# A change to a kernel

A Trainium2 kernel in raw Bass. Each change is traced through the code before it is run; then its result is given, and at the end why.

## The inputs

From the reference program:

~~~python
kernel_name = 'mk_vit_tower_d1_tok_img256_r4_666a66'
~~~

The reference program's inputs, by name, type and shape:

~~~text
x: float32 [8, 64, 56, 56]
L0_tok_W1: float32 [576, 64]
L0_tok_b1: float32 [64]
L0_tok_W2: float32 [64, 576]
L0_tok_b2: float32 [576]
L0_tok_W3: float32 [576, 64]
L0_tok_b3: float32 [64]
L0_attn_nu_log: float32 [128]
L0_attn_theta_log: float32 [128]
L0_attn_gamma_log: float32 [128]
L0_attn_B_re: float32 [128, 64]
L0_attn_B_im: float32 [128, 64]
L0_attn_C_re: float32 [64, 128]
L0_attn_C_im: float32 [64, 128]
L0_attn_D: float32 [64, 64]
L0_ffn_Wr: float32 [64, 8]
L0_ffn_br: float32 [8]
L0_ffn_W1: float32 [8, 64, 64]
L0_ffn_b1: float32 [8, 64]
L0_ffn_g1: float32 [8, 64]
L0_ffn_be1: float32 [8, 64]
L0_ffn_m1: float32 [8, 64]
L0_ffn_v1: float32 [8, 64]
L0_ffn_W2: float32 [8, 64, 64]
L0_ffn_b2: float32 [8, 64]
L0_ffn_g2: float32 [8, 64]
L0_ffn_be2: float32 [8, 64]
L0_ffn_m2: float32 [8, 64]
L0_ffn_v2: float32 [8, 64]
L0_ffn_Wo: float32 [8, 64, 64]
L0_ffn_bo: float32 [8, 64]
~~~

## The kernel

This version passes the check below. Parts that the changes do not touch are left out, as marked.

~~~python
from contextlib import ExitStack
import concourse.bass as bass
from concourse import mybir
F32 = mybir.dt.float32
F32R = mybir.dt.float32r
I32 = mybir.dt.int32
ALU = mybir.AluOpType
ACT = mybir.ActivationFunctionType
AX_X = mybir.AxisListType.X
NB, C, HH, WW = 8, 64, 56, 56
PAIRS = HH // 2
TOK = NB * WW
TAPS = 9
NS = 128
T = 4
J = WW // T
BJ = NB * J
CH = 2 * J
NE = 8
NQ = NE // 2
LN_EPS = 1e-5
BN_EPS = 1e-3
FULL = 6
LAST = 5
GBANKS = 4
TURN_BACK_AT = 1
FILLS = 20
S_TILES = [("s", k) for k in range(9)]
L_TILES = [("l1", 0), ("l1", 1)]
# ... lines 30 to 33 left out
G_TILES = S_TILES + L_TILES
NG = len(G_TILES)
LAG = {"s": 1, "l1": 4, "l2": 4}
PER = {"s": 9, "l1": 8, "l2": 8}
CONST_AT = {"ident": (128, 0, 128), "center": (128, 128, 128), "emask": (32, 256, 8), "ehalf": (32, 264, 128),
            "pmask": (32, 392, 2), "dup8": (8, 394, 32)}
CONST_COLUMNS = 426
def valid(step):
    return not isinstance(step, int) or 0 <= step < PAIRS
def g_bank(parity, idx):
    return (NG * parity + idx) % GBANKS
def g_previous(it, parity, idx):
    bank, back, i = g_bank(parity, idx), 0, idx - 1
    while back < 3:
        while i >= 0:
            kind, k = G_TILES[i]
            if g_bank((parity + back) % 2, i) == bank and valid(it - back - LAG[kind]):
                return kind, k, it - back - LAG[kind]
            i -= 1
        back, i = back + 1, NG - 1
    return None
def drive(eng, body, before=None):
    for it in range(FULL):
        if before and it in before:
            before[it]()
        body(it, it % 2)
    with eng.Fori(0, (PAIRS - FULL) // 2) as i:
        for k in range(2):
            body(2 * i + (FULL + k), (FULL + k) % 2)
    for it in range(PAIRS, PAIRS + LAST + 1):
        body(it, it % 2)
def after(eng, sem, step, per=1, n=None):
    if valid(step):
        eng.wait_ge(sem, per * step + (per if n is None else n))
def middle(ap, axis, n):
    v = ap.unsqueeze(axis)
    shape = list(v.shape)
    shape[axis] = n
    return v.broadcast_to(shape)
def build(nc, d, out):
    with ExitStack() as ctx:
        def sb(name, shape, dt=F32):
            return ctx.enter_context(nc.sbuf_tensor(name, shape, dt))
        def sem(name):
            return ctx.enter_context(nc.semaphore(name))
        bank = [ctx.enter_context(nc.psum_tensor(f"bank{i}", [128, 512], F32)) for i in range(8)]
        B_HO, B_FY, B_T, B_M = 4, 5, 6, 7
        consts = sb("consts", [128, CONST_COLUMNS])
        def constant(name):
            rows, at, columns = CONST_AT[name]
            return consts[0:rows, at:at + columns]
        ident, center, emask, ehalf, pmask, dup8 = (constant(n) for n in CONST_AT)
        ehalf_r = sb("ehalf_r", [32, 128], F32R)
        w_conv = sb("w_conv", [128, 4, 128])
        w_convC = sb("w_convC", [128, 2, C])
        w_conv_hi = sb("w_conv_hi", [128, 3, 128], F32R)
        w_conv_lo = sb("w_conv_lo", [128, 3, 128], F32R)
        b1col = sb("b1col", [128, 1])
        w2raw = sb("w2raw", [128, C * TAPS])
        w_gate = sb("w_gate", [128, 8, 128])
        w_gate_hi = sb("w_gate_hi", [128, 8, 128], F32R)
        w_gate_lo = sb("w_gate_lo", [128, 8, 128], F32R)
        w_gateB = sb("w_gateB", [128, 128])
        b2raw = sb("b2raw", [128, TAPS])
        b2col = sb("b2col", [128, 9])
        w_mixA = sb("w_mixA", [128, 8, C])
        w_mixB = sb("w_mixB", [128, 128])
        b3col = sb("b3col", [128, 1])
        logs = sb("logs", [128, 3])
        exps = sb("exps", [128, 3])
        mags = sb("mags", [128, 2])
        ang = sb("ang", [128, 4, 2])
        trig = sb("trig", [128, 2])
        lam = sb("lam", [128, 3, T + 1])
        rot = sb("rot", [128, 2, CH + 2])
        stepper = sb("stepper", [128, 3, 7])
        nturn = sb("nturn", [128, 1])
        powers = sb("powers", [128, 3, 16])
        small = sb("small", [128, 32])
        small_i = sb("small_i", [128, 4], I32)
        b_raw = sb("b_raw", [128, 2, 2, C])
        g_in = sb("g_in", [128, T, 2, 128])
        w_in_hi = sb("w_in_hi", [128, 2, T, NS], F32R)
        w_in_lo = sb("w_in_lo", [128, 2, T, NS], F32R)
        c_raw = sb("c_raw", [C, 2, NS])
        d_raw = sb("d_raw", [C, 2, C])
        ct = sb("ct", [128, 3, C])
        w_st = sb("w_st", [128, 2, T, C])
# ... lines 122 to 132 left out
        w_l2 = sb("w_l2", [128, NQ, 128])
        w_l3 = sb("w_l3", [128, NQ, C])
        c1col = sb("c1col", [128, NQ])
        nc2col = sb("nc2col", [128, NQ])
        c2m = sb("c2m", [128, NQ, 32])
        bo_raw = sb("bo_raw", [8, C])
        w_cst = sb("w_cst", [32, 128])
        wr_raw = sb("wr_raw", [128, NE])
        w_rt = sb("w_rt", [128, 16])
        br_row = sb("br_row", [1, 2, NE])
        ones_row = sb("ones_row", [1, 128])
        halfpow = sb("halfpow", [112, 8])
        xa = sb("xa", [128, 2, NB, WW + 2])
# ... lines 146 to 168 left out
        h2 = sb("h2", [128, 2, TOK])
        fsum = sb("fsum", [128, WW])
        lmax = sb("lmax", [WW, 2])
        lsub = sb("lsub", [WW, 16])
        lexp = sb("lexp", [WW, 16])
        lsum = sb("lsum", [WW, 2])
        lrec = sb("lrec", [WW, 2])
        wfull = sb("wfull", [WW, 16])
        wtok = sb("wtok", [128, 32])
        wmask = sb("wmask", [32, 8, WW], F32R)
        wts = sb("wts", [32, WW])
        csts = sb("csts", [128, WW])
        h2c = sb("h2c", [128, TOK])
        wbs = sb("wbs", [128, 8, WW])
        z1 = sb("z1", [128, 4, TOK])
        z2 = sb("z2", [128, 4, TOK])
        fin = sb("fin", [128, TOK])
        ostage = sb("ostage", [BJ, 2, 2, T * C])
        (consts_in, tok_in, ssm_in, ffn_in, pads_zeroed, gate_assembled, tok_high, tok_weights, exps_ready, angles_ready, trig_ready, g_ready,
         win_turned, ct_turned, ct_ready, lag_made, ssm_weights, bnvar_ready, bnpow_ready,
         pcol_made, adiag_ready, arow_made, c2m_ready, cst_made, ffn_weights, dve_chain, x_split, xlo_ready,
         h1hi_ready, h1s_ready, wfull_ready, whi_ready, csts_ready, h2c_ready) = [sem(n) for n in (
             "consts_in", "tok_in", "ssm_in", "ffn_in", "pads_zeroed", "gate_assembled", "tok_high", "tok_weights", "exps_ready", "angles_ready", "trig_ready",
             "g_ready", "win_turned", "ct_turned", "ct_ready", "lag_made", "ssm_weights",
             "bnvar_ready", "bnpow_ready", "pcol_made", "adiag_ready", "arow_made", "c2m_ready", "cst_made", "ffn_weights", "dve_chain",
             "x_split", "xlo_ready", "h1hi_ready", "h1s_ready", "wfull_ready", "whi_ready", "csts_ready", "h2c_ready")]
        x_in = [sem("x_in0"), sem("x_in1")]
        stored = [sem("stored0"), sem("stored1")]
        (conv_done, h1_ready, s_done, gate_ready, gated_ready, mix_part, h_ready,
         ft_done, sq_ready, ssum_ready, var_ready, rstd_ready, xnt_ready, bt_done, xn_ready,
         u_done, m_ready, uin_ready, carry_a, carry_b, carry_ready, z_ready, n_ready, st_ready, y_done, h2_ready,
         fsum_ready, rt_done, lmax_ready, lsub_ready, lexp_ready, lsum_ready, lrec_ready, wtok_ready, wt_done, wmask_ready,
         wts_ready, wb_done, wbs_ready, l1_done, z1_ready, l2_done, z2_ready, l3_part, fin_ready,
         ot_done, out_ready) = [sem(n) for n in (
             "conv_done", "h1_ready", "s_done", "gate_ready", "gated_ready", "mix_part", "h_ready",
             "ft_done", "sq_ready", "ssum_ready", "var_ready", "rstd_ready", "xnt_ready", "bt_done", "xn_ready",
             "u_done", "m_ready", "uin_ready", "carry_a", "carry_b", "carry_ready", "z_ready", "n_ready", "st_ready", "y_done",
             "h2_ready", "fsum_ready", "rt_done", "lmax_ready", "lsub_ready", "lexp_ready", "lsum_ready", "lrec_ready", "wtok_ready",
             "wt_done", "wmask_ready", "wts_ready", "wb_done", "wbs_ready", "l1_done", "z1_ready", "l2_done",
             "z2_ready", "l3_part", "fin_ready", "ot_done", "out_ready")]
        ft_done = [ft_done, sem("ft_done2")]
        sq_ready = [sq_ready, sem("sq_ready2")]
        ssum_ready = [ssum_ready, sem("ssum_ready2")]
        var_ready = [var_ready, sem("var_ready2")]
        rstd_ready = [rstd_ready, sem("rstd_ready2")]
        xnt_ready = [xnt_ready, sem("xnt_ready2")]
        bt_done = [bt_done, sem("bt_done2")]
        xn_ready = [xn_ready, sem("xn_ready2")]
        xhi_ready = [sem("xhi_ready"), sem("xhi_ready2")]
        x_rows = d["x"].rearrange("b c (p q) w -> q p c b w", q=2)
        o_rows = out.rearrange("b (p q j t) c -> q p b j (t c)", q=2, j=J, t=T)
        w1v = d["L0_tok_W1"].rearrange("(c ki kj) n -> c ki kj n", ki=3, kj=3)
        w3v = d["L0_tok_W3"].rearrange("(c ki kj) n -> c ki kj n", ki=3, kj=3)
        halves = (slice(0, 64), slice(64, 128))
        other = (halves[1], halves[0])
        def gate_input(k, r):
            if k < 6:
                return xa[:, r, :, k // 2:k // 2 + WW]
            return xc[:, k - 6, r] if k < 8 else xb[:, r]
        loads = {"consts": 1, "tok": 28, "ssm": 0, "ffn": 0}
        block = ctx.enter_context(nc.Block())
        def x_arrived(eng, s, q):
            eng.wait_ge(x_in[q], 64 * s + (128 - 64 * q))
        @block.sync
        def _(sp):
            def load_x(s, q):
                if not valid(s):
                    return
                if not (isinstance(s, int) and s < 2):
                    after(sp, conv_done, s - 2)
                    after(sp, gated_ready, s - 2, 9)
                below = xz_view() if isinstance(s, int) and s == PAIRS - 1 else x_rows[0][s + 1]
                above = xz_view() if isinstance(s, int) and s == 0 else x_rows[1][s - 1]
                for half in range(2):
                    sp.dma_start(xa[halves[half], q, :, 1:WW + 1], x_rows[half][s]).then_inc(x_in[q], 16)
                    sp.dma_start(xb[halves[half], q, :, 0:WW - 1], (below, above)[half][:, :, 1:WW]).then_inc(x_in[q], 16)
                for par, row in ((0, above), (1, below)):
                    sp.dma_start(xc[0:64, par, q, :, 1:WW], row[:, :, 0:WW - 1]).then_inc(x_in[q], 16)
                    sp.dma_start(xc[64:128, par, q], row).then_inc(x_in[q], 16)
            def xz_view():
                return d["zeros"].rearrange("c (b w) -> c b w", b=NB)
            def ld(group, dst, src):
                loads[group] += 1
                sp.dma_start(dst, src).then_inc({"ssm": ssm_in, "ffn": ffn_in}[group], 16)
            for k, n in enumerate(("nu_log", "theta_log", "gamma_log")):
                ld("ssm", logs[:, k:k + 1], d[f"L0_attn_{n}"].rearrange("(c k) -> c k", k=1))
            for k, n in enumerate(("re", "im")):
                ld("ssm", c_raw[:, k, :], d[f"L0_attn_C_{n}"])
                for hf in range(2):
                    ld("ssm", b_raw[:, k, hf, :], d[f"L0_attn_B_{n}"])
            for k in range(2):
                ld("ssm", d_raw[:, k, :], d["L0_attn_D"])
            for s in range(2):
                load_x(s, s)
            for k, n in enumerate(("b1", "m1", "be1", "b2", "m2", "be2", "g1", "g2", "v1", "v2")):
                ld("ffn", praw[NQ * k:NQ * k + NQ, :], d[f"L0_ffn_{n}"].rearrange("(q e) h -> q (e h)", e=2))
            for hf in halves:
                ld("ffn", w_l1[hf, :].rearrange("p (e h) -> p e h", e=NE), d["L0_ffn_W1"].rearrange("e d h -> d e h"))
                ld("ffn", wr_raw[hf, :], d["L0_ffn_Wr"])
            w2v = d["L0_ffn_W2"].rearrange("(q e) h k -> e h q k", e=2)
            wov = d["L0_ffn_Wo"].rearrange("(q e) h k -> e h q k", e=2)
            for e in range(2):
                ld("ffn", w_l2[halves[e], :, halves[e]], w2v[e])
                ld("ffn", w_l3[halves[e]], wov[e])
            ld("ffn", bo_raw[:], d["L0_ffn_bo"])
            for k in range(2):
                ld("ffn", br_row[:, k, :], d["L0_ffn_br"].rearrange("(o e) -> o e", o=1))
            def store(s, q):
                if valid(s):
                    after(sp, out_ready, s)
                    for par in range(2):
                        sp.dma_start(o_rows[par][s], ostage[:, q, par, :]).then_inc(stored[q], 16)
            def body_io(it, q):
                s = it + 1
                if not isinstance(s, int) or s >= 2:
                    load_x(s, (q + 1) % 2)
                store(it - 5, (q + 1) % 2)
            for it in range(FULL):
                body_io(it, it % 2)
            with sp.Fori(0, (PAIRS - FULL) // 2 - 1) as i:
                for k in range(2):
                    body_io(2 * i + (FULL + k), (FULL + k) % 2)
            for it in range(PAIRS - 2, PAIRS + LAST + 1):
                body_io(it, it % 2)
            for q in range(2):
                sp.wait_ge(stored[q], 16 * PAIRS)
        @block.gpsimd
        def _(pool):
            fills = [(xa[:, :, :, 0:1], 0.0), (xa[:, :, :, WW + 1:WW + 2], 0.0), (xb[:, :, :, WW - 1:WW], 0.0),
# ... lines 298 to 301 left out
                     (u[:], 0.0), (halfpow[:], -0.5), (bnhalf[:], -0.5)]
            assert len(fills) == FILLS
            for k, (tile, value) in enumerate(fills):
                nc.gpsimd.memset(tile, value).then_inc(pads_zeroed, 1)
                pool.wait_ge(pads_zeroed, k + 1)
            pool.wait_ge(tok_in, 16 * loads["tok"])
            nc.gpsimd.tensor_scalar(w_mixB[:], w_mixB[:], 0.5, None, ALU.mult).then_inc(tok_weights, 1)
            nc.gpsimd.tensor_scalar(w_mixA[:], w_mixA[:], 0.5, None, ALU.mult).then_inc(tok_weights, 1)
            pool.wait_ge(tok_high, 1)
            nc.gpsimd.tensor_tensor(w_conv_lo[:], w_conv[:, 0:3], w_conv_hi[:].bitcast(F32), ALU.subtract)\
                .then_inc(tok_weights, 1)
            nc.gpsimd.tensor_tensor(w_gate_lo[:], w_gate[:], w_gate_hi[:].bitcast(F32), ALU.subtract)\
                .then_inc(tok_weights, 1)
            def batch_norms():
                pool.wait_ge(bnvar_ready, 1)
                nc.gpsimd.tensor_tensor(acol[:].rearrange("p a q -> p (a q)"),
                                        acol[:].rearrange("p a q -> p (a q)"), bnhalf[:], ALU.pow).then_inc(bnpow_ready, 1)
            def body(it, q):
# ... lines 320 to 336 left out
                    after(pool, n_ready, b, 2)
                    after(pool, y_done, b - 1)
                    nc.gpsimd.tensor_tensor(xst[:, 0:NB], n_cos[:, 0:NB], n_sin[:, NB:], ALU.subtract).then_inc(st_ready, 1)
                    nc.gpsimd.tensor_tensor(xst[:, NB:], n_cos[:, NB:], n_sin[:, 0:NB], ALU.add).then_inc(st_ready, 1)
                if valid(dd):
                    after(pool, csts_ready, dd)
                    after(pool, h2_ready, dd)
                    after(pool, fin_ready, dd - 1)
                    nc.gpsimd.tensor_tensor(h2c[:].rearrange("p (b w) -> p b w", b=NB),
                                            h2[:, q, :].rearrange("p (b w) -> p b w", b=NB), middle(csts[:], 1, NB),
                                            ALU.add).then_inc(h2c_ready, 1)
            drive(pool, body, {3: batch_norms})
        @block.scalar
        def _(act):
            tok_loads = []
            def ld(dst, src):
                tok_loads.append(act.dma_start(dst, src).then_inc(tok_in, 16))
            act.dma_start(consts[:], d["consts"]).then_inc(consts_in, 16)
            for hf in halves:
                ld(w2raw[hf, :], d["L0_tok_W2"])
                ld(b2raw[hf, :], d["L0_tok_b2"].rearrange("(c k) -> c k", k=TAPS))
                ld(b1col[hf, :], d["L0_tok_b1"].rearrange("(c k) -> c k", k=1))
            for half, col, ki in ((0, 0, 1), (0, 1, 0), (1, 0, 2), (1, 1, 1)):
                ld(w_conv[halves[half], 0:3, halves[col]], w1v[:, ki])
                ld(w_mixA[:, 0:6].rearrange("p (kj k) n -> p k kj n", k=2)[halves[half], col], w3v[:, ki])
            for par, ki in ((0, 0), (1, 2)):
                for kj in range(2):
                    ld(w_convC[halves[kj], par], w1v[:, ki, kj])
                    ld(w_mixA[halves[kj], 6 + par], w3v[:, ki, kj])
                ld(w_conv[other[par], 3, halves[par]], w1v[:, ki, 2])
                ld(w_mixB[other[par], halves[par]], w3v[:, ki, 2])
            for hf in halves:
                ld(b3col[hf, :], d["L0_tok_b3"].rearrange("(c k) -> c k", k=1))
            assert len(tok_loads) == loads["tok"]
            act.wait_ge(pads_zeroed, FILLS)
            act.wait_ge(tok_in, 16 * loads["tok"])
            w2t = w2raw[:].rearrange("p (c ki kj) -> p ki kj c", ki=3, kj=3)
            b2t = b2raw[:].rearrange("p (ki kj) -> p ki kj", ki=3)
            wg = w_gate[:, 0:6].rearrange("p (kj k) n -> p k kj n", k=2)
            b2o = b2col[:, 0:6].rearrange("p (kj k) -> p k kj", k=2)
            for par, col, ki in ((0, 0, 1), (0, 1, 2), (1, 0, 0), (1, 1, 1)):
                nc.scalar.copy(wg[:, par, :, halves[col]], w2t[:, ki])
                nc.scalar.activation(b2o[halves[col], par], b2t[halves[col], ki], ACT.Copy, scale=0.5)
            for par, ki in ((0, 0), (1, 2)):
                for kj in range(2):
                    nc.scalar.copy(w_gate[:, 6 + par, halves[kj]], w2t[:, ki, kj])
                    nc.scalar.activation(b2col[halves[kj], 6 + par:7 + par], b2t[halves[kj], ki, kj:kj + 1], ACT.Copy,
                                         scale=0.5)
                nc.scalar.activation(b2col[other[par], 8:9], b2t[other[par], ki, 2:3], ACT.Copy, scale=0.5)
                nc.scalar.copy(w_gateB[halves[par], other[par]], w2t[halves[par], ki, 2]).then_inc(gate_assembled, 1)
            act.wait_ge(gate_assembled, 2)
            nc.scalar.copy(w_conv_hi[:], w_conv[:, 0:3])
            nc.scalar.copy(w_gate_hi[:], w_gate[:]).then_inc(tok_high, 1)
            act.wait_ge(angles_ready, 1)
            nc.scalar.activation(trig[:], ang[:, 3, :], ACT.Sin).then_inc(trig_ready, 1)
            def square(ln, s, q):
                if valid(s):
                    after(act, ft_done[ln], s)
                    after(act, ssum_ready[ln], s - 1)
                    nc.scalar.activation(sq[:, ln, :], bank[B_T][0:BJ, :], ACT.Square).then_inc(sq_ready[ln], 1)
            def turned_back(ln, s, q, dst):
                if valid(s):
                    after(act, bt_done[ln], s)
                    for par in range(2):
                        v = bank[B_M][halves[par], 0:TOK].rearrange("p (t g) -> p g t", t=T)
                        nc.scalar.copy(dst[halves[par], q, par, :].rearrange("p (g t) -> p g t", t=T), v)\
                            .then_inc(xhi_ready[ln], 1)
            def body(it, q):
                c, a, b, y, dd, f = it, it - 1, it - 2, it - 3, it - 4, it - 5
                r = (q + 1) % 2
                def tanh(k):
                    if valid(a):
                        after(act, s_done, a, 9, k + 1)
                        after(act, gated_ready, a if k >= 4 else a - 1, 9, k - 3 if k >= 4 else k + 6)
                        g = bank[g_bank(q, k)][:, 0:TOK]
                        nc.scalar.activation(gate[:, k % 4, :], g, ACT.Tanh, bias=b2col[:, k:k + 1], scale=0.5)\
                            .then_inc(gate_ready, 1)
                tanh(0)
                tanh(1)
                if valid(dd):
                    after(act, lsub_ready, dd)
                    after(act, lsum_ready, dd - 1)
                    nc.scalar.activation(lexp[:], lsub[:], ACT.Exp).then_inc(lexp_ready, 1)
                square(0, b, q)
                tanh(2)
                tanh(3)
                if valid(f):
                    after(act, ot_done, f)
                    if valid(f - 2):
                        act.wait_ge(stored[r], 32 * (((f - 2) if isinstance(f, int) else f - 2) // 2) + 32) \
                            if isinstance(f, int) else act.wait_ge(stored[r], 16 * (f - 2) + (32 if r == 0 else 16))
                    nc.scalar.copy(ostage[:, r].rearrange("p q (t c) -> p t q c", t=T),
                                   bank[B_FY][0:BJ, :].rearrange("p (t q c) -> p t q c", t=T, q=2)).then_inc(out_ready, 1)
                tanh(4)
                if valid(dd):
                    after(act, wb_done, dd)
                    after(act, z2_ready, dd - 1, 8)
                    nc.scalar.copy(wbs[:], bank[B_M][:, 0:TOK].rearrange("p (q x) -> p q x", q=8)).then_inc(wbs_ready, 1)
                    after(act, h2c_ready, dd - 1)
                    nc.scalar.copy(csts[:], bank[B_M][:, TOK:TOK + WW]).then_inc(csts_ready, 1)
                tanh(5)
                tanh(6)
                if valid(b):
                    after(act, y_done, b - 2)
                turned_back(0, b, q, xn1)
                square(1, y, r)
                tanh(7)
                tanh(8)
                if valid(c):
                    after(act, conv_done, c)
                    after(act, s_done, c - 2, 9)
                    for par in range(2):
                        nc.scalar.activation(h1s[halves[par], q, par, :], bank[B_FY][halves[par], 0:TOK], ACT.Relu,
                                             bias=b1col[halves[par], 0:1]).then_inc(h1hi_ready, 1)
                    nc.scalar.activation(h1[:, q, :], bank[B_FY][:, 0:TOK], ACT.Relu, bias=b1col[:, 0:1]).then_inc(h1_ready, 1)
                if valid(a):
                    after(act, mix_part, a, 9)
                    after(act, h2_ready, a - 2)
                    nc.scalar.activation(h[:, r, :], bank[B_HO][:, 0:TOK], ACT.Identity, bias=b3col[:, 0:1]).then_inc(h_ready, 1)
                for k in range(8):
                    if k == TURN_BACK_AT + 2 and valid(y):
                        after(act, l1_done, y - 2, 8)
                        turned_back(1, y, r, xn2)
                    if valid(dd):
                        after(act, l1_done, dd, 8, k + 1)
                        after(act, l2_done, dd if k >= 4 else dd - 1, 8, k - 3 if k >= 4 else k + 5)
                        g = bank[g_bank(q, G_TILES.index(("l1", k)))][:, 0:TOK]
                        nc.scalar.activation(z1[:, k % 4, :], g, ACT.Relu, bias=c1col[:, k // 2:k // 2 + 1])\
                            .then_inc(z1_ready, 1)
            drive(act, body, {4: lambda: act.wait_ge(ffn_weights, 1)})
        @block.vector
        def _(dve):
            chain = [0]
            def link(ins):
                chain[0] += 1
                ins.then_inc(dve_chain, 1)
                dve.wait_ge(dve_chain, chain[0])
            V = nc.vector
            def exp_of(dst, x, width):
                n, p, sc = small[:, 0:width], small[:, 8:8 + width], small_i[:, 0:width]
                red = small[:, 16:16 + width]
                link(V.tensor_scalar(n, x, 1.4426950408889634, MAGIC, ALU.mult, ALU.add))
                link(V.tensor_scalar(n, n, MAGIC, None, ALU.subtract))
                link(V.tensor_scalar(n, n, -126.0, 127.0, ALU.max, ALU.min))
                link(V.scalar_tensor_tensor(red, n, -0.693145751953125, x, ALU.mult, ALU.add))
                link(V.scalar_tensor_tensor(red, n, -1.4286068203094172e-06, red, ALU.mult, ALU.add))
                link(V.tensor_scalar(p, red, 1.0 / 5040.0, None, ALU.mult))
                for f in (720.0, 120.0, 24.0, 6.0, 2.0, 1.0):
                    link(V.scalar_tensor_tensor(p, p, 1.0 / f, red, ALU.add, ALU.mult))
                link(V.tensor_scalar(p, p, 1.0, None, ALU.add))
                link(V.tensor_scalar(sc, n, 127.0, 8388608.0, ALU.add, ALU.mult))
                link(V.tensor_tensor(dst, p, sc.bitcast(F32), ALU.mult))
            TWO_PI_HI, TWO_PI_LO, MAGIC = 6.28125, 0.0019353071795864769, 12582912.0
            dve.wait_ge(ssm_in, 16 * loads["ssm"])
            exp_of(exps[:], logs[:], 3)
            link(V.tensor_scalar(small[:, 24:25], exps[:, 0:1], -1.0, None, ALU.mult))
            link(V.tensor_scalar(small[:, 25:26], exps[:, 0:1], -float(T), None, ALU.mult))
            exp_of(mags[:], small[:, 24:26], 2)
            link(V.tensor_copy(ang[:, 0, 0:1], exps[:, 1:2]))
            link(V.tensor_scalar(ang[:, 0, 1:2], exps[:, 1:2], 1.5707963267948966, None, ALU.add))
            link(V.tensor_scalar(ang[:, 1, :], ang[:, 0, :], 0.15915494309189535, MAGIC, ALU.mult, ALU.add))
            link(V.tensor_scalar(ang[:, 1, :], ang[:, 1, :], MAGIC, None, ALU.subtract))
            link(V.scalar_tensor_tensor(ang[:, 2, :], ang[:, 1, :], -TWO_PI_HI, ang[:, 0, :], ALU.mult, ALU.add))
            link(V.scalar_tensor_tensor(ang[:, 3, :], ang[:, 1, :], -TWO_PI_LO, ang[:, 2, :], ALU.mult, ALU.add))
            V.tensor_scalar(ang[:, 3, :], ang[:, 3, :], 3.1415925, -3.1415925, ALU.min, ALU.max).then_inc(angles_ready, 1)
            dve.wait_ge(trig_ready, 1)
            def first_term(at, x, s, w):
                return V.tensor_scalar(powers[:, 0:x.shape[1], at:at + w], x, s[0], None, ALU.mult)
            def second_term(dst, at, x, s, w):
                V.scalar_tensor_tensor(dst[:, 0], x[:, 1], s[2], powers[:, 0, at:at + w], ALU.mult, ALU.add)
                ins = V.scalar_tensor_tensor(dst[:, 1], x[:, 0], s[1], powers[:, 1, at:at + w], ALU.mult, ALU.add)
                if dst.shape[1] == 3:
                    ins = V.scalar_tensor_tensor(dst[:, 2], x[:, 0], s[2], powers[:, 2, at:at + w], ALU.mult, ALU.add)
                return ins
            def column(numbers, k):
                return [numbers[:, c, k:k + 1] for c in range(3)]
            V.memset(lam[:, 0, 0:1], 1.0)
            V.memset(lam[:, 1:3, 0:1], 0.0)
            V.memset(rot[:, 0, 1:2], 1.0)
            V.memset(rot[:, 1, 1:2], 0.0)
            V.memset(decay[:], 0.0)
            for first, m in ((lam[:, :, 1:2], mags[:, 0:1]), (stepper[:, :, 0:1], 1.0)):
                V.tensor_scalar(first[:, 0], trig[:, 1:2], m, None, ALU.mult)
                V.tensor_scalar(first[:, 1], trig[:, 0:1], m, None, ALU.mult)
                ins = V.tensor_scalar(first[:, 2], trig[:, 0:1], m, -1.0, ALU.mult, ALU.mult)
            link(ins)
            dv = decay[:].rearrange("p (g c) -> p g c", c=CH + 1)
            V.tensor_scalar(dv[:, :, 1:], dv[:, :, 1:], mags[:, 1:2], None, ALU.add)
            V.tensor_scalar(g_in[:, 0], b_raw[:].rearrange("p k a c -> p k (a c)"), exps[:, 2:3], None, ALU.mult)
            for m in range(1, 8):
                s, n = column(stepper, m - 1), 1 << max(m - 3, 0)
# ... lines 528 to 552 left out
            for k in range(1, T):
                for c, si in ((0, 2), (1, 1)):
                    ins = V.scalar_tensor_tensor(g_in[:, k, c], g_in[:, 0, 1 - c], lam[:, si, k:k + 1], g_in[:, k, c],
                                                 ALU.mult, ALU.add)
            ins.then_inc(g_ready, 1)
            dve.wait_ge(ct_turned, 1)
            V.tensor_copy(ct[:, 0, :], bank[2][:, 0:C])
# ... lines 560 to 579 left out
            def split(hi, lo, w):
                link(V.tensor_copy(hi, w))
                return V.tensor_tensor(lo, w, hi.bitcast(F32), ALU.subtract)
            def expert_weights():
                dve.wait_ge(ffn_in, 16 * loads["ffn"])
                dve.wait_ge(pcol_made, 1)
                link(V.tensor_copy(pcol[:].rearrange("p a q -> p (a q)"), bank[0][:, 0:40]))
                V.tensor_scalar(acol[:], pcol[:, 8:10], BN_EPS, None, ALU.add).then_inc(bnvar_ready, 1)
                dve.wait_ge(bnpow_ready, 1)
                link(V.tensor_tensor(acol[:], acol[:], pcol[:, 6:8], ALU.mult))
                dve.wait_ge(consts_in, 16 * loads["consts"])
                for k in range(2 * NQ):
                    V.tensor_scalar(adiag[:, k, :], ident, acol[:, k // NQ, k % NQ:k % NQ + 1], None, ALU.mult)
# ... lines 593 to 597 left out
                V.tensor_scalar(nc2col[:], pcol[:, 3], -1.0, None, ALU.mult)
                for e, hf in enumerate(halves):
                    for qq in range(NQ):
                        dst = c2m[hf, qq, :].rearrange("p (r e) -> p r e", r=4)[:, :, 2 * qq + e:2 * qq + e + 1]
                        V.tensor_copy(dst, middle(pcol[hf, 3, qq:qq + 1], 1, 4))
                for k, hf in enumerate(halves):
                    V.tensor_scalar(w_rt[hf, NE * k:NE * k + NE], wr_raw[hf, :], 1.0 / NB, None, ALU.mult)
                V.tensor_copy(ehalf_r[:], ehalf).then_inc(adiag_ready, 1)
                dve.wait_ge(arow_made, 2)
# ... lines 607 to 610 left out
                dve.wait_ge(cst_made, 1)
                for k, hf in enumerate(halves):
                    ins = V.tensor_scalar(w_cst[:, hf], bank[3][0:32, 0:C], pmask[:, k:k + 1], None, ALU.mult)
                ins.then_inc(ffn_weights, 1)
            hct = bank[B_T][0:BJ, :].rearrange("p (g c) -> p g c", c=C)
            def channel_sums(ln, s):
                if valid(s):
                    after(dve, sq_ready[ln], s)
                    V.tensor_reduce(ssum[:, ln, :], sq[:, ln, :].rearrange("p (g c) -> p g c", c=C), AX_X, ALU.add)\
                        .then_inc(ssum_ready[ln], 1)
            def variance(ln, s):
                if valid(s):
                    after(dve, ssum_ready[ln], s)
                    after(dve, rstd_ready[ln], s - 1)
                    V.tensor_scalar(varr[:, ln, :], ssum[:, ln, :], 1.0 / C, LN_EPS, ALU.mult, ALU.add)\
                        .then_inc(var_ready[ln], 1)
            def normalise(ln, s):
                if valid(s):
                    after(dve, rstd_ready[ln], s)
                    after(dve, bt_done[ln], s - 1)
                    V.tensor_tensor(xnt[:, ln, :].rearrange("p (g c) -> p g c", c=C), hct, middle(rstd[:, ln, :], 2, C),
                                    ALU.mult).then_inc(xnt_ready[ln], 1)
            def body(it, q):
                c, a, b, y, dd, f = it, it - 1, it - 2, it - 3, it - 4, it - 5
                r = (q + 1) % 2
                def gating(k):
                    if valid(a):
                        after(dve, gate_ready, a, 9, k + 1)
                        after(dve, mix_part, a if k >= 4 else a - 1, 9, k - 3 if k >= 4 else k + 6)
                        V.scalar_tensor_tensor(gated[:, k % 4, :].rearrange("p (b w) -> p b w", b=NB),
                                               gate[:, k % 4, :].rearrange("p (b w) -> p b w", b=NB), 1.0, gate_input(k, r),
                                               ALU.add, ALU.mult).then_inc(gated_ready, 1)
                def low_parts(ln, s, buf, dst):
                    if valid(s):
                        for par in range(2):
                            after(dve, xhi_ready[ln], s, 2, par + 1)
                            v = bank[B_M][halves[par], 0:TOK].rearrange("p (t g) -> p g t", t=T)
                            hi, lo = (dst[hf, buf, par, :].rearrange("p (g t) -> p g t", t=T) for hf in (halves[par], other[par]))
                            V.tensor_tensor(lo, v, hi.bitcast(F32), ALU.subtract).then_inc(xn_ready[ln], 1)
                def softmax_max():
                    if valid(dd):
                        lg = bank[B_M][0:WW, 0:16].rearrange("p (r e) -> p r e", r=2)
                        after(dve, rt_done, dd)
                        V.tensor_reduce(lmax[:], lg, AX_X, ALU.max).then_inc(lmax_ready, 1)
                        after(dve, lmax_ready, dd)
                        V.tensor_tensor(lsub[:].rearrange("p (r e) -> p r e", r=2), lg, middle(lmax[:], 2, NE), ALU.subtract)\
                            .then_inc(lsub_ready, 1)
                def softmax_sum():
                    if valid(dd):
                        after(dve, lexp_ready, dd)
                        V.tensor_reduce(lsum[:], lexp[:].rearrange("p (r e) -> p r e", r=2), AX_X, ALU.add)\
                            .then_inc(lsum_ready, 1)
                def softmax_reciprocal():
                    if valid(dd):
                        after(dve, lsum_ready, dd)
                        V.reciprocal(lrec[:], lsum[:]).then_inc(lrec_ready, 1)
                def softmax_weights():
                    if valid(dd):
                        after(dve, lrec_ready, dd)
                        after(dve, wt_done, dd - 1)
                        V.tensor_tensor(wfull[:].rearrange("p (r e) -> p r e", r=2), lexp[:].rearrange("p (r e) -> p r e", r=2),
                                        middle(lrec[:], 2, NE), ALU.mult).then_inc(wfull_ready, 1)
                def weights_high():
                    if valid(dd):
                        after(dve, wfull_ready, dd)
                        V.tensor_copy(wtok[0:WW, 0:16].bitcast(F32R), wfull[:]).then_inc(whi_ready, 1)
                def weights_low():
                    if valid(dd):
                        after(dve, whi_ready, dd)
                        V.tensor_tensor(wtok[0:WW, 16:32], wfull[:], wtok[0:WW, 0:16], ALU.subtract).then_inc(wtok_ready, 1)
                def split_rows():
                    if valid(c):
                        x_arrived(dve, c, q)
                        after(dve, conv_done, c - 1)
                        V.tensor_copy(xa_hi[:], xa[:, q]).then_inc(x_split, 1)
                def spread_weights():
                    if valid(dd):
                        after(dve, wt_done, dd)
                        after(dve, wb_done, dd - 1)
                        V.tensor_tensor(wmask[:], middle(bank[B_M][0:32, 64:64 + WW], 1, 8), middle(emask, 2, WW),
                                        ALU.mult).then_inc(wmask_ready, 1)
                        V.tensor_copy(wts[:], bank[B_M][0:32, 64:64 + WW]).then_inc(wts_ready, 1)
                def second_residual():
                    if valid(y):
                        after(dve, y_done, y)
                        after(dve, h2c_ready, y - 2)
                        after(dve, ft_done[1], y - 2)
                        V.tensor_tensor(h2[:, r, :], bank[B_FY][:, 0:TOK], h[:, r, :], ALU.add).then_inc(h2_ready, 1)
# ... lines 699 to 729 left out
                def expert(k):
                    if valid(dd):
                        after(dve, l2_done, dd, 8, k + 1)
                        after(dve, l3_part, dd if k >= 4 else dd - 1, 8, k - 3 if k >= 4 else k + 5)
                        if k == 0:
                            after(dve, wbs_ready, dd)
                        g = bank[g_bank(q, G_TILES.index(("l2", k)))][:, 0:TOK]
                        V.scalar_tensor_tensor(z2[:, k % 4, :].rearrange("p (b x) -> p b x", b=NB),
                                               g.rearrange("p (b x) -> p b x", b=NB), nc2col[:, k // 2:k // 2 + 1],
                                               middle(wbs[:, k, :], 1, NB), ALU.max, ALU.mult).then_inc(z2_ready, 1)
                if valid(b):
                    after(dve, uin_ready, b - 1, 2)
                    after(dve, u_done, b)
                    src = bank[B_T][:, 0:4 * BJ].rearrange("p (g c) -> p g c", c=CH)
                    for dst, tr in ((m_cos, 0), (m_sin, 1)):
                        V.tensor_tensor(dst[:], src, middle(rot[:, tr, 1:1 + CH], 1, 2 * NB), ALU.mult).then_inc(m_ready, 1)
                    if not (isinstance(b, int) and b == 0):
                        zl = z[:, :, CH:CH + 1].rearrange("p (k b) o -> p k (b o)", k=2)
# ... lines 748 to 760 left out
                if valid(b):
                    after(dve, z_ready, b)
                    after(dve, st_ready, b - 1, 2)
                    for dst, tr in ((n_cos, 0), (n_sin, 1)):
                        V.tensor_tensor(dst[:], z[:, :, 0:CH], middle(rot[:, tr, 0:CH], 1, 2 * NB), ALU.mult)\
                            .then_inc(n_ready, 1)
                expert(2)
# ... lines 768 to 783 left out
        def _(pe):
            def mm(dst, lhsT, rhs, start=True, stop=True):
                return nc.tensor.matmul(dst, lhsT, rhs, start=start, stop=stop, skip_group_check=True)
            pe.wait_ge(consts_in, 16 * loads["consts"])
            pe.wait_ge(ssm_in, 16 * loads["ssm"])
            for c in range(2):
                ins = nc.tensor.transpose(bank[2][:, C * c:C * c + C], c_raw[:, c, :], ident[0:C, 0:C])
            ins.then_inc(ct_turned, 1)
            pe.wait_ge(g_ready, 1)
            for k in range(T):
                for c in range(2):
# ... lines 795 to 805 left out
            ins.then_inc(lag_made, 1)
            pe.wait_ge(tok_weights, 4)
            pe.wait_ge(ssm_weights, 1)
            def expert_weights():
                after(pe, gate_ready, 1, 9)
                pe.wait_ge(ffn_in, 16 * loads["ffn"])
                nc.tensor.transpose(bank[0][:, 0:40], praw[:], ident[0:40, 0:40]).then_inc(pcol_made, 1)
                pe.wait_ge(adiag_ready, 1)
                for k in range(2):
                    mm(bank[1 + k][:], onesq[:], adiag[:, NQ * k:NQ * k + NQ, :]).then_inc(arow_made, 1)
                for qq in range(NQ):
                    mm(bank[3][0:32, 0:C], c2m[:, qq, :], w_l3[:, qq, :], qq == 0, False)
                mm(bank[3][0:32, 0:C], dup8, bo_raw[:], False, True).then_inc(cst_made, 1)
                pe.wait_ge(ffn_weights, 1)
            def free_bank(it, q, idx):
                prev = g_previous(it, q, idx)
                if prev:
                    kind, k, s = prev
                    after(pe, {"s": gate_ready, "l1": z1_ready, "l2": z2_ready}[kind], s, PER[kind], k + 1)
                return bank[g_bank(q, idx)][:, 0:TOK]
            def body(it, q):
# ... lines 827 to 840 left out
                def mix_product(k):
                    if not valid(a):
                        return
                    after(pe, gated_ready, a, 9, k + 1)
                    if k < 8:
                        ins = mm(bank[B_HO][halves[k % 2], 0:TOK], w_mixA[:, k, :], gated[:, k % 4, :], k < 2, False)
                    else:
                        ins = mm(bank[B_HO][:, 0:TOK], w_mixB[:], gated[:, k % 4, :], False, True)
                    ins.then_inc(mix_part, 1)
                def turn(ln, s, src):
                    if not valid(s):
                        return
                    for t in range(T):
                        ins = mm(bank[B_T][0:BJ, 128 * t:128 * t + 128], src(t), center)
                    ins.then_inc(ft_done[ln], 1)
                def turn_back(ln, s):
                    if not valid(s):
                        return
                    after(pe, xnt_ready[ln], s)
                    for t in range(T):
                        ins = nc.tensor.transpose(bank[B_M][:, BJ * t:BJ * t + BJ], xnt[:, ln, 128 * t:128 * t + 128],
                                                  ident[0:BJ, 0:BJ])
                    ins.then_inc(bt_done[ln], 1)
                def logits():
                    if valid(dd):
                        after(pe, fsum_ready, dd)
                        mm(bank[B_M][0:WW, 0:16], fsum[:], w_rt[:], True, False)
                        mm(bank[B_M][0:WW, 0:16], ones_row[:, 0:WW], br_row[:].rearrange("p r e -> p (r e)"), False, True)\
                            .then_inc(rt_done, 1)
                def output_turn():
                    if valid(f):
                        after(pe, fin_ready, f)
                        after(pe, h1_ready, it - 1)
                        for t in range(T):
                            ins = nc.tensor.transpose(bank[B_FY][0:BJ, 128 * t:128 * t + 128], fin[:, t::T], ident)
                        ins.then_inc(ot_done, 1)
                def own_tokens():
                    if valid(y):
                        after(pe, out_ready, f)
                        after(pe, h1_ready, it - 1)
                        o = bank[B_FY][:, 0:TOK].rearrange("p (g t) -> p g t", t=T)
                        for k in range(T):
                            for par in range(2):
                                mm(o[halves[par], :, k:T], w_lag[:, k, :],
                                   xn1[:, r, par, :].bitcast(F32).rearrange("p (g t) -> p g t", t=T)[:, :, 0:T - k],
                                   k == 0, False)
                def states_to_output():
                    if valid(y):
                        after(pe, st_ready, y, 2)
                        ot = bank[B_FY][:, 0:TOK].rearrange("p (b j t) -> p t b j", b=NB, t=T)
                        for t in range(T):
                            for cc in range(2):
                                for par in range(2):
                                    ins = mm(ot[halves[par], t], w_st[:, cc, t, :],
                                             xst[:, NB * cc:NB * cc + NB, J * par:J * par + J], False,
                                             t == T - 1 and cc == 1)
                        ins.then_inc(y_done, 1)
                def weights_turn():
                    if valid(dd):
                        after(pe, wtok_ready, dd)
                        nc.tensor.transpose(bank[B_M][0:32, 64:192], wtok[:], ident).then_inc(wt_done, 1)
                def weights_spread():
                    if valid(dd):
                        after(pe, wmask_ready, dd)
                        after(pe, wts_ready, dd)
                        mm(bank[B_M][:, 0:TOK], ehalf_r[:], wmask[:].rearrange("p q x -> p (q x)"))
                        mm(bank[B_M][:, TOK:TOK + WW], w_cst[:], wts[:]).then_inc(wb_done, 1)
# ... lines 908 to 918 left out
                def conv_outer():
                    if valid(c):
                        for par in range(2):
                            mm(bank[B_FY][halves[par], 0:TOK], w_convC[:, par, :], xc[:, par, q], False, False)
                        mm(bank[B_FY][:, 0:TOK], w_conv[:, 3, :], xb[:, q], False, True).then_inc(conv_done, 1)
# ... lines 924 to 959 left out
                def l1(k):
                    if valid(dd):
                        o = free_bank(it, q, G_TILES.index(("l1", k)))
                        ws = slice(128 * (k // 2), 128 * (k // 2) + 128)
                        if k == 0:
                            after(pe, xn_ready[1], dd, 2)
                        mm(o, w_l1_hi[:, ws], xn2[:, q, k % 2, :], True, False)
                        mm(o, w_l1_lo[:, ws], xn2[:, q, k % 2, :], False, True).then_inc(l1_done, 1)
                def l2(k):
                    if valid(dd):
                        o = free_bank(it, q, G_TILES.index(("l2", k)))
                        after(pe, z1_ready, dd, 8, k + 1)
                        mm(o, w_l2[:, k // 2, :], z1[:, k % 4, :]).then_inc(l2_done, 1)
                def l3(k):
                    if valid(dd):
                        if k == 0:
                            after(pe, h_ready, a)
                        after(pe, z2_ready, dd, 8, k + 1)
                        mm(bank[B_HO][halves[k % 2], 0:TOK], w_l3[:, k // 2, :], z2[:, k % 4, :], k < 2, k >= 6)\
                            .then_inc(l3_part, 1)
# ... lines 980 to 1004 left out
_INS = ["x", "L0_tok_W1", "L0_tok_b1", "L0_tok_W2", "L0_tok_b2", "L0_tok_W3", "L0_tok_b3",
# ... lines 1006 to 1023 left out
def kernel(**inputs):
# ... lines 1025 to 1032 left out
    for name, a in given.items():
        arrays[f"in_{name}_dram"] = a
        d[name] = nc.dram_tensor(f"in_{name}_dram", a.shape, _mybir.dt.from_np(a.dtype), kind="ExternalInput").ap()
    out = nc.dram_tensor("out_0_dram", (NB, HH * WW, C), F32, kind="ExternalOutput").ap()
# ... lines 1037 to 1040 left out
~~~

## The check

Each version is built for the chip and then run in the instruction-level simulator with its race detector on. The run must end, and the outputs must be finite and agree with the reference within bounds. A version can fail by a data race, a semaphore race, a deadlock, NaN or inf, wrong values, a read of memory that it has not written, or a refusal by the build. The simulator fills memory that was never written with NaN and refuses most reads of bytes that still belong to an earlier tile. The race detector takes semaphore waits and drains, with what follows from them, as order. Queue order serves between TensorE's matmuls and transposes, except in the row-tile case below; on another engine it does not order a compute instruction's write after an earlier compute instruction's read, whatever the distance. It also counts as data races, when nothing orders them, two engines on one PSUM bank and 32-partition quadrant, reads included; two matmuls from different row tiles of one tiling mode into one bank and quadrant; and two Pool instructions in which different Q7 cores both read or both write the same 16 partitions, the cores being counted from each operand's start partition. A wait on an engine's compute instruction covers its earlier compute instructions. Most reads of SBUF or PSUM bytes last written under another tensor's name are refused, padding included.

## Change 1, to the kernel above

~~~diff
--- before.py
+++ after.py
@@ -184,11 +184,11 @@
         z2 = sb("z2", [128, 4, TOK])
         fin = sb("fin", [128, TOK])
         ostage = sb("ostage", [BJ, 2, 2, T * C])
-        (consts_in, tok_in, ssm_in, ffn_in, pads_zeroed, gate_assembled, tok_high, tok_weights, exps_ready, angles_ready, trig_ready, g_ready,
+        (consts_in, tok_in, ssm_in, ffn_in, logs_in, pads_zeroed, gate_assembled, tok_high, tok_weights, exps_ready, angles_ready, trig_ready, g_ready,
          win_turned, ct_turned, ct_ready, lag_made, ssm_weights, bnvar_ready, bnpow_ready,
          pcol_made, adiag_ready, arow_made, c2m_ready, cst_made, ffn_weights, dve_chain, x_split, xlo_ready,
          h1hi_ready, h1s_ready, wfull_ready, whi_ready, csts_ready, h2c_ready) = [sem(n) for n in (
-             "consts_in", "tok_in", "ssm_in", "ffn_in", "pads_zeroed", "gate_assembled", "tok_high", "tok_weights", "exps_ready", "angles_ready", "trig_ready",
+             "consts_in", "tok_in", "ssm_in", "ffn_in", "logs_in", "pads_zeroed", "gate_assembled", "tok_high", "tok_weights", "exps_ready", "angles_ready", "trig_ready",
              "g_ready", "win_turned", "ct_turned", "ct_ready", "lag_made", "ssm_weights",
              "bnvar_ready", "bnpow_ready", "pcol_made", "adiag_ready", "arow_made", "c2m_ready", "cst_made", "ffn_weights", "dve_chain",
              "x_split", "xlo_ready", "h1hi_ready", "h1s_ready", "wfull_ready", "whi_ready", "csts_ready", "h2c_ready")]
@@ -225,7 +225,9 @@
             if k < 6:
                 return xa[:, r, :, k // 2:k // 2 + WW]
             return xc[:, k - 6, r] if k < 8 else xb[:, r]
-        loads = {"consts": 1, "tok": 28, "ssm": 0, "ffn": 0}
+        loads = {"consts": 1, "tok": 20, "logs": 3, "ssm": 0, "ffn": 0}
+        def twice(src, axis=0):
+            return middle(src, axis, 2)
         block = ctx.enter_context(nc.Block())
         def x_arrived(eng, s, q):
             eng.wait_ge(x_in[q], 64 * s + (128 - 64 * q))
@@ -251,28 +253,24 @@
                 loads[group] += 1
                 sp.dma_start(dst, src).then_inc({"ssm": ssm_in, "ffn": ffn_in}[group], 16)
             for k, n in enumerate(("nu_log", "theta_log", "gamma_log")):
-                ld("ssm", logs[:, k:k + 1], d[f"L0_attn_{n}"].rearrange("(c k) -> c k", k=1))
+                sp.dma_start(logs[:, k:k + 1], d[f"L0_attn_{n}"].rearrange("(c k) -> c k", k=1)).then_inc(logs_in, 16)
             for k, n in enumerate(("re", "im")):
                 ld("ssm", c_raw[:, k, :], d[f"L0_attn_C_{n}"])
-                for hf in range(2):
-                    ld("ssm", b_raw[:, k, hf, :], d[f"L0_attn_B_{n}"])
-            for k in range(2):
-                ld("ssm", d_raw[:, k, :], d["L0_attn_D"])
+                ld("ssm", b_raw[:, k], twice(d[f"L0_attn_B_{n}"], 1))
+            ld("ssm", d_raw[:], twice(d["L0_attn_D"], 1))
             for s in range(2):
                 load_x(s, s)
             for k, n in enumerate(("b1", "m1", "be1", "b2", "m2", "be2", "g1", "g2", "v1", "v2")):
                 ld("ffn", praw[NQ * k:NQ * k + NQ, :], d[f"L0_ffn_{n}"].rearrange("(q e) h -> q (e h)", e=2))
             for hf in halves:
                 ld("ffn", w_l1[hf, :].rearrange("p (e h) -> p e h", e=NE), d["L0_ffn_W1"].rearrange("e d h -> d e h"))
-                ld("ffn", wr_raw[hf, :], d["L0_ffn_Wr"])
+            ld("ffn", wr_raw[:], twice(d["L0_ffn_Wr"]))
             w2v = d["L0_ffn_W2"].rearrange("(q e) h k -> e h q k", e=2)
-            wov = d["L0_ffn_Wo"].rearrange("(q e) h k -> e h q k", e=2)
             for e in range(2):
                 ld("ffn", w_l2[halves[e], :, halves[e]], w2v[e])
-                ld("ffn", w_l3[halves[e]], wov[e])
+            ld("ffn", w_l3[:], d["L0_ffn_Wo"].rearrange("(q e) h k -> (e h) q k", e=2))
             ld("ffn", bo_raw[:], d["L0_ffn_bo"])
-            for k in range(2):
-                ld("ffn", br_row[:, k, :], d["L0_ffn_br"].rearrange("(o e) -> o e", o=1))
+            ld("ffn", br_row[:], twice(d["L0_ffn_br"].rearrange("(o e) -> o e", o=1), 1))
             def store(s, q):
                 if valid(s):
                     after(sp, out_ready, s)
@@ -352,22 +350,21 @@
             def ld(dst, src):
                 tok_loads.append(act.dma_start(dst, src).then_inc(tok_in, 16))
             act.dma_start(consts[:], d["consts"]).then_inc(consts_in, 16)
-            for hf in halves:
-                ld(w2raw[hf, :], d["L0_tok_W2"])
-                ld(b2raw[hf, :], d["L0_tok_b2"].rearrange("(c k) -> c k", k=TAPS))
-                ld(b1col[hf, :], d["L0_tok_b1"].rearrange("(c k) -> c k", k=1))
+            ld(w2raw[:], twice(d["L0_tok_W2"]))
+            ld(b2raw[:], twice(d["L0_tok_b2"].rearrange("(c k) -> c k", k=TAPS)))
+            ld(b1col[:], twice(d["L0_tok_b1"].rearrange("(c k) -> c k", k=1)))
+            ld(b3col[:], twice(d["L0_tok_b3"].rearrange("(c k) -> c k", k=1)))
             for half, col, ki in ((0, 0, 1), (0, 1, 0), (1, 0, 2), (1, 1, 1)):
                 ld(w_conv[halves[half], 0:3, halves[col]], w1v[:, ki])
                 ld(w_mixA[:, 0:6].rearrange("p (kj k) n -> p k kj n", k=2)[halves[half], col], w3v[:, ki])
             for par, ki in ((0, 0), (1, 2)):
-                for kj in range(2):
-                    ld(w_convC[halves[kj], par], w1v[:, ki, kj])
-                    ld(w_mixA[halves[kj], 6 + par], w3v[:, ki, kj])
+                ld(w_convC[:, par], w1v[:, ki, 0:2].rearrange("c kj n -> kj c n"))
+                ld(w_mixA[:, 6 + par], w3v[:, ki, 0:2].rearrange("c kj n -> kj c n"))
                 ld(w_conv[other[par], 3, halves[par]], w1v[:, ki, 2])
                 ld(w_mixB[other[par], halves[par]], w3v[:, ki, 2])
-            for hf in halves:
-                ld(b3col[hf, :], d["L0_tok_b3"].rearrange("(c k) -> c k", k=1))
             assert len(tok_loads) == loads["tok"]
+            act.wait_ge(angles_ready, 1)
+            nc.scalar.activation(trig[:], ang[:, 3, :], ACT.Sin).then_inc(trig_ready, 1)
             act.wait_ge(pads_zeroed, FILLS)
             act.wait_ge(tok_in, 16 * loads["tok"])
             w2t = w2raw[:].rearrange("p (c ki kj) -> p ki kj c", ki=3, kj=3)
@@ -387,8 +384,6 @@
             act.wait_ge(gate_assembled, 2)
             nc.scalar.copy(w_conv_hi[:], w_conv[:, 0:3])
             nc.scalar.copy(w_gate_hi[:], w_gate[:]).then_inc(tok_high, 1)
-            act.wait_ge(angles_ready, 1)
-            nc.scalar.activation(trig[:], ang[:, 3, :], ACT.Sin).then_inc(trig_ready, 1)
             def square(ln, s, q):
                 if valid(s):
                     after(act, ft_done[ln], s)
@@ -487,18 +482,19 @@
                 link(V.tensor_scalar(sc, n, 127.0, 8388608.0, ALU.add, ALU.mult))
                 link(V.tensor_tensor(dst, p, sc.bitcast(F32), ALU.mult))
             TWO_PI_HI, TWO_PI_LO, MAGIC = 6.28125, 0.0019353071795864769, 12582912.0
-            dve.wait_ge(ssm_in, 16 * loads["ssm"])
+            dve.wait_ge(logs_in, 16 * loads["logs"])
             exp_of(exps[:], logs[:], 3)
-            link(V.tensor_scalar(small[:, 24:25], exps[:, 0:1], -1.0, None, ALU.mult))
-            link(V.tensor_scalar(small[:, 25:26], exps[:, 0:1], -float(T), None, ALU.mult))
-            exp_of(mags[:], small[:, 24:26], 2)
-            link(V.tensor_copy(ang[:, 0, 0:1], exps[:, 1:2]))
+            V.tensor_copy(ang[:, 0, 0:1], exps[:, 1:2])
             link(V.tensor_scalar(ang[:, 0, 1:2], exps[:, 1:2], 1.5707963267948966, None, ALU.add))
             link(V.tensor_scalar(ang[:, 1, :], ang[:, 0, :], 0.15915494309189535, MAGIC, ALU.mult, ALU.add))
             link(V.tensor_scalar(ang[:, 1, :], ang[:, 1, :], MAGIC, None, ALU.subtract))
             link(V.scalar_tensor_tensor(ang[:, 2, :], ang[:, 1, :], -TWO_PI_HI, ang[:, 0, :], ALU.mult, ALU.add))
             link(V.scalar_tensor_tensor(ang[:, 3, :], ang[:, 1, :], -TWO_PI_LO, ang[:, 2, :], ALU.mult, ALU.add))
             V.tensor_scalar(ang[:, 3, :], ang[:, 3, :], 3.1415925, -3.1415925, ALU.min, ALU.max).then_inc(angles_ready, 1)
+            V.tensor_scalar(small[:, 24:25], exps[:, 0:1], -1.0, None, ALU.mult)
+            link(V.tensor_scalar(small[:, 25:26], exps[:, 0:1], -float(T), None, ALU.mult))
+            exp_of(mags[:], small[:, 24:26], 2)
+            dve.wait_ge(ssm_in, 16 * loads["ssm"])
             dve.wait_ge(trig_ready, 1)
             def first_term(at, x, s, w):
                 return V.tensor_scalar(powers[:, 0:x.shape[1], at:at + w], x, s[0], None, ALU.mult)
~~~

### Trace

1. The diff, hunk by hunk.
 - Semaphore list: `logs_in` added after `ffn_in`, in the tuple and in the name list.
 - `loads`: `"tok"` 28 to 20, `"logs": 3` added. New helper `twice(src, axis=0)`, which is `middle(src, axis, 2)`.
 - SP loads: the three `logs` columns now raise `logs_in`. `b_raw`, `d_raw`, `wr_raw`, `br_row` use a doubled source, and `w_l3` becomes one DMA.
 - ACT loads: `w2raw`, `b2raw`, `b1col`, `b3col` doubled. `w_convC[:, par]` and `w_mixA[:, 6 + par]` become one DMA each.
 - ACT order: the `angles_ready` wait and the `Sin` on `trig` move ahead of `act.wait_ge(pads_zeroed, FILLS)` and the `tok_in` wait.
 - DVE prologue: first wait is `logs_in`. The angle chain runs before the `mags` chain, the `ssm_in` wait comes later, and two instructions lose `link`.

2. Names. `logs_in` holds place five in both lists, so every later name keeps its semaphore. About a hundred semaphores against the 256 on the core, of which some are reserved: closed.

3. Counts. ACT issues 4 doubled loads, 4 x 2 in the first loop and 2 x 4 in the second: 4 + 8 + 8 = 20, so the assert holds and the waits ask for 320. SP's `ssm` loads are 2 `c_raw`, 2 `b_raw` and 1 `d_raw`: 5, counted by `ld`, waited at 80. `logs_in` gets 3 x 16 = 48 and is waited at 48. Each wait is for the full total, so no partial sum can satisfy it.

4. Shapes of the merged loads. Is `w2raw[:]`, [128, 576], compatible with a source [2, 64, 576]? The store already pairs `o_rows[par][s]`, [8, 14, 256], with `ostage[:, q, par, :]`, [112, 256], so equal element order with a different rank is accepted. Row 64*h + c receives W2 row c, as the two half loads did. `b2raw`, `b1col`, `b3col` and `wr_raw` are alike. `b_raw[:, k]` is [128, 2, 64] and `twice(B, 1)` is [128, 2, 64]. `d_raw` is [64, 2, 64] on both sides, `br_row` [1, 2, 8] on both sides. The repeated element is on the source side, which the Trainium skill's page on DMA permits ("A source may repeat").

5. `w_convC[:, par]` takes `"c kj n -> kj c n"`, [2, 64, 64]: partition 64*kj + c, as `halves[kj]` gave. `w_mixA[:, 6 + par]` is the same. For `w_l3`, `(e h)` has e step 64*64 and h step 64, which merges into one step of 64 over 128 rows; row 64*e + h matches `halves[e]`. The bytes written are the same union as before. Descriptor counts stay in the hundreds.

6. DVE chain. Does the unlinked `V.tensor_copy(ang[:, 0, 0:1], ...)` leave its reader open? The next instruction is linked, and a wait on an engine's compute instruction covers its earlier compute instructions, so `ang[:, 0, :]` is ordered before it is read. `small[:, 24:25]` is covered by the link on column 25. The first `exp_of` uses columns 0-2, 8-10 and 16-18, disjoint from 24 and 25. `exps` was linked at the end of `exp_of`. Closed.

7. Does the moved `ssm_in` wait leave a reader ahead of it? `b_raw` is read in the `g_in[:, 0]` scaling, after `dve.wait_ge(ssm_in, ...)`. PE keeps its own `ssm_in` wait for `c_raw`. `logs` is read only after `logs_in`. Closed.

8. Can ACT's early wait deadlock? `angles_ready` needs only DVE's first chain, which needs only `logs_in` from SP. SP's loads for s = 0 and 1 wait for nothing. ACT issues all 20 loads before the wait. No cycle.

9. What did the old place of `Sin` carry? Before, ACT ran `wait_ge(pads_zeroed, FILLS)`, then `wait_ge(tok_in, ...)`, the copies, and only then `Sin` with `trig_ready`. DVE's `dve.wait_ge(trig_ready, 1)` therefore also placed DVE after all 20 of Pool's memsets. Now `Sin` stands ahead of the pads wait, so `trig_ready` says nothing of `pads_zeroed`.

10. Does DVE read any filled bytes? Pool fills `xa[:, :, :, 0:1]` and `xa[:, :, :, WW + 1:WW + 2]`. DVE's `split_rows` runs `V.tensor_copy(xa_hi[:], xa[:, q])`, all 58 columns, so columns 0 and 57 are among them. Its waits are `x_arrived(dve, c, q)` and `after(dve, conv_done, c - 1)`.

11. Trip c = 0, q = 0. `x_arrived` asks for `x_in[0] >= 128`. SP's loads of `xa` write columns 1 to 56 and are issued without waiting for Pool, so this gives no order to the pads. `conv_done` for -1 is not valid, so no wait is made. At it = 0 the gating, layer norm, softmax and expert parts are all skipped, since a, b, y and dd are negative.

12. Does another wait in DVE's prologue bring the order back? `ct_turned` comes from PE after `consts_in` and `ssm_in` only. PE's tie to Pool is `pe.wait_ge(tok_weights, 4)`, which stands after `lag_made`. DVE waits printed after that point (`pcol_made`, `bnpow_ready`) belong to `expert_weights`, not to trip 0. Lines 560 to 579 and the tail of the vector block are left out; no printed DVE line waits on `pads_zeroed` or `tok_weights`.

13. Trip c = 1: `conv_done` >= 1 comes from PE after `tok_weights` 4, which Pool raises after its fills. So trip 1, the middle trips and the last are ordered. Only the first copy is exposed.

14. Other users of the old order. PE reads `w_conv_hi` and `w_gate_hi` behind `tok_weights` 4, and Pool reached that through `tok_high`. ACT keeps its own pads and `tok_in` waits before it writes `w_gate`, `w_gateB` and `b2col`. Pool reads its own fills behind its own waits. These stay closed.

15. Forecast. The loads, counts, shapes and the DVE chain hold. What remains is Pool's memset of `xa`'s edge columns against DVE's first `xa_hi` copy, whose printed order ran through `trig_ready` and is gone. The values would most likely be right, since the fills are short against the prologue, but the race detector counts order rather than time. An unprinted DVE wait on `pads_zeroed` would make it a pass. On the printed lines, a data race is expected first.

Verdict before the run: it fails with a data race (chance of passing: 37 in 100).

### Result

The version failed with a data race.

~~~text
RaceCondition: Single-core race (core 0)
READ(xa) without proper synchronization with prior op WRITE(xa) which is Pool instruction #5, but this READ is only synchronized with Pool instructions through #4.
Prior Instruction I-299 :  PL Memset out=[dt.float32@xa_set:[[928, 128], [58, 16]]] mode=Const constant=0  update:S[pads_zeroed]++1
Current Instruction I-1564 : DVE TensorCopy wait:S[x_in0]>=128 out=[dt.float32r@xa_hi_set:[[464, 128], [1, 464]]] in=[dt.float32@xa_set:[[928, 128], [1, 464]]]  update:S[x_split]++1
~~~

## Trying a fix

Steps 9 to 11 found this. The READ is DVE's `xa_hi` copy behind `x_in0` >= 128 alone; the WRITE is Pool's one-column memset of `xa`, instruction #5, beyond the covered #4. DVE needs its own `pads_zeroed` wait at the `trig_ready` wait, where the old order entered.

~~~diff
--- before.py
+++ after.py
@@ -496,4 +496,5 @@
             exp_of(mags[:], small[:, 24:26], 2)
             dve.wait_ge(ssm_in, 16 * loads["ssm"])
+            dve.wait_ge(pads_zeroed, FILLS)
             dve.wait_ge(trig_ready, 1)
             def first_term(at, x, s, w):
~~~

All 20 memsets raise `pads_zeroed`, and nothing printed raises it further, so the wait for `FILLS` puts both edge columns before every later DVE instruction. Pool's fills wait only on themselves, so no cycle arises, and the early `Sin` stays. The old `trig_ready` also carried `tok_in` and ACT's copies; a left-out DVE line resting on those would race next, which is unlikely. Chance of passing: 90 in 100.

The patched version passed the check.

The pass confirms that the fills were the only order this check still missed; the forecast's risk that some left-out DVE line needed `tok_in` or ACT's copies did not come about. The patch cures the fault; the patched version was not run on a chip. It gives up the overlap of Pool's fills with DVE's work from `first_term` on. A wait just ahead of DVE's body trips would also order the `xa_hi` copy.

## Why change 1 failed

In the passing kernel ACT waited for all of Pool's fills before `Sin`, so DVE's wait on `trig_ready` ordered the fills too.

The rule that decides is that engines are ordered only by semaphores, as the Trainium skill's architecture overview states. The same page calls unsynchronised access a real hazard, so a chip may read unfilled edges. The DVE prologue comes before the first copy, but its length is not an order, and how often a chip would read unfilled edges was not measured.

The trace in hindsight. The forecast was right, and by the real cause. Steps 9 to 11 decided it, and they hold. Step 12 rested partly on left-out lines; the result settles that no unprinted DVE wait restores the order. The patched version keeps the merged loads and unlinked DVE instructions, which supports steps 3 to 7 under this check. Step 15's guess that the values would likely be right stays not run.

To carry over. When an instruction that raises a semaphore is moved ahead of other waits on its engine, list what each waiter on that semaphore inherited from those waits, and check the first trip, where the loop's own waits are skipped.
